# A change to a kernel

A Trainium2 kernel in raw Bass. Each change is traced through the code before it is run; then its result is given, and at the end why.

## The inputs

From the reference program:

~~~python
kernel_name = 'mk_macaron_d1_jaxref_r4_75b678'
_drawn_inputs = setup_inputs
def setup_inputs(seed: int=0):
    np.random.seed(seed)
    _w = jnp.asarray
    def _L0_attn_setup():
        import jax, jax.numpy as jnp
        import numpy as np
        D_MODEL = 256
        D_K = 256
        B = 4
        T = 512
        key = jax.random.key(seed)
        k_x, k_q, k_k, k_v = jax.random.split(key, 4)
        s = 1.0 / np.sqrt(D_MODEL)
        return {'x': jax.random.normal(k_x, (B, T, D_MODEL), dtype=jnp.float32), 'Wq': jax.random.normal(k_q, (D_MODEL, D_K), dtype=jnp.float32) * s, 'Wk': jax.random.normal(k_k, (D_MODEL, D_K), dtype=jnp.float32) * s, 'Wv': jax.random.normal(k_v, (D_MODEL, D_K), dtype=jnp.float32) * s}
    _L0_attn_in = _L0_attn_setup()
    def _L0_ffn_setup():
        import jax, jax.numpy as jnp
        import numpy as np
        BLOCK = 16
        _GRID = jnp.array([0.0, 0.5, 1.0, 1.5, 2.0, 3.0, 4.0, 6.0], dtype=jnp.float32)
        _MID = jnp.array([0.25, 0.75, 1.25, 1.75, 2.5, 3.5, 5.0], dtype=jnp.float32)
        def fp4_quant_dequant(x):
            shape = x.shape
            xb = x.reshape(shape[:-1] + (shape[-1] // BLOCK, BLOCK))
            scale = jnp.max(jnp.abs(xb), axis=-1, keepdims=True) / 6.0
            scale = jnp.maximum(scale, jnp.float32(1e-12))
            xn = xb / scale
            idx = jnp.searchsorted(_MID, jnp.abs(xn))
            q = _GRID[idx] * jnp.sign(xn) * scale
            return q.reshape(shape)
        def fp4_linear(x, w):
            xq = fp4_quant_dequant(x)
            wq = fp4_quant_dequant(w)
            return jnp.einsum('bsk,nk->bsn', xq, wq)
        key = jax.random.key(seed)
        k1, k2, k3, k4 = jax.random.split(key, 4)
        H, I = (256, 704)
        x = jax.random.normal(k1, (4, 1024, H), dtype=jnp.float32)
        w_gate = jax.random.normal(k2, (I, H), dtype=jnp.float32) * 0.02
        w_up = jax.random.normal(k3, (I, H), dtype=jnp.float32) * 0.02
        w_down = jax.random.normal(k4, (H, I), dtype=jnp.float32) * 0.02
        return {'x': x, 'w_gate': w_gate, 'w_up': w_up, 'w_down': w_down}
    _L0_ffn_in = _L0_ffn_setup()
    _d = {'L0_attn_x': _L0_attn_in['x'], 'L0_attn_Wq': _L0_attn_in['Wq'], 'L0_attn_Wk': _L0_attn_in['Wk'], 'L0_attn_Wv': _L0_attn_in['Wv'], 'L0_ffn_w_gate': _L0_ffn_in['w_gate'], 'L0_ffn_w_up': _L0_ffn_in['w_up'], 'L0_ffn_w_down': _L0_ffn_in['w_down']}
    _x0 = _d['L0_attn_x']
    _d['L0_attn_x'] = jax.random.normal(jax.random.fold_in(jax.random.key(seed), 1), (4, 2048, 256), dtype=_x0.dtype)
    del _x0
    return _d
def setup_inputs(seed=0):
    import zlib
    import numpy as np
    out = dict(_drawn_inputs(seed))
    spreads = {}
    factors = {}
    for name, (base, spread) in spreads.items():
        noise = np.random.default_rng([zlib.crc32(name.encode()), seed]).standard_normal(out[name].shape)
        drawn = base * np.exp(spread * noise) if base else spread * noise
        out[name] = jnp.asarray(drawn.astype(out[name].dtype))
    for name, factor in factors.items():
        out[name] = (out[name] * factor).astype(out[name].dtype)
    return out
~~~

## The kernel

This version passes the check below. Parts that the changes do not touch are left out, as marked.

~~~python
import concourse.bass as bass
from concourse import mybir
from contextlib import ExitStack
def macaron_block_kernel(nc, x_in, wq_in, wk_in, wv_in, wg_in, wu_in, wd_in, out):
    f32, f16, bf16, i32, i16 = (mybir.dt.float32, mybir.dt.float16, mybir.dt.bfloat16, mybir.dt.int32,
                                mybir.dt.int16)
    ALU, ACT, AX = mybir.AluOpType, mybir.ActivationFunctionType, mybir.AxisListType
    P = 128
    B, T, D = x_in.shape
    F = wg_in.shape[0]
    NT = B * T // P
    TB = T // P
    NP = NT // 2
# ... lines 14 to 45 left out
    with ctx:
        def sb(name, shape, dt):
            return ctx.enter_context(nc.sbuf_tensor(name, shape, dt))
        def sem(name):
            return ctx.enter_context(nc.semaphore(name))
        x_sb = sb("x_sb", [P, NT * D], f32)
# ... lines 52 to 128 left out
        hsp2 = carve(4 * HB, f16)
        hsh, hsl = hsp2[:, 0:2 * HB], hsp2[:, 2 * HB:4 * HB]
        hmx, hpw, hin = (carve(2) for _ in range(3))
        hfc = [carve(2) for _ in range(2)]
        assert at[0] <= pT_late
        hT = [carve(2 * F, f16) for _ in range(4)]
        at[0] = x_end
        wn = carve(RT * D, i16)
        wq16 = carve(2 * RT * D, f16)
        d_raw = carve(2 * F)
        dy = carve(2 * F)
        dn = carve(2 * F, i16)
        FW = F + FR
        dq16 = carve(2 * 2 * FW, f16).rearrange("p (l t f) -> p l t f", l=2, t=2)
        wq_raw, wk_raw, wv_raw = (carve(KT * D) for _ in range(3))
        wqT, wkT = (carve(KT * D) for _ in range(2))
        NB1, NB2 = RT * XB, 2 * HB
        wam, wsc, wri, wsp, wsd = (carve(NB1) for _ in range(5))
        wsh, wsl = (carve(NB1, f16) for _ in range(2))
        dam, dsc, dri, dsp, dsd = (carve(NB2) for _ in range(5))
        dsh, dsl = (carve(NB2, f16) for _ in range(2))
        am = carve(5)
        gam = carve(4)
        gpw = carve(4)
        gin = carve(4)
        gup = carve(4)
        mam, mgm, mpw, min_, mup = (carve(1) for _ in range(5))
        ones = carve(P)
        peak = [carve(2) for _ in range(4)]
        assert at[0] <= keys_end
        at[0] = keys_end
        w_raw = carve(RT * D)
        wy = carve(RT * D)
        ps = ctx.enter_context(nc.psum_tensor("ps", [P, 8, 512], f32))
        psf = ps.rearrange("p a c -> p (a c)")
        ps_gate, ps_up = ([psf[:, 1536 * u + F * k:1536 * u + F * (k + 1)] for u in range(2)] for k in range(2))
        GU_CUTS = (0, 512, 1024, 2 * F)
        ps_dn = [ps[:, 6 + u, 0:D] for u in range(2)]
        ps_m = ps[:, 7, :]
        ps_s = ps[:, 0:6, :].rearrange("p a c -> p (a c)")
        ps_o = [ps[:, k, 0:D] for k in (6, 2, 7)]
        ps_a, ps_b = ps[:, 7, :], ps[:, 5, :]
        ps_a0 = [ps[:, k, :] for k in (1, 2, 4, 5)]
        ld_gate, ld_mid, ld_up, ld_down, ld_q, ld_k, ld_v = (
            sem(f"loaded_{n}") for n in ("gate", "gate_and_up", "up", "down", "q", "k", "v"))
        ld_gate_b = sem("loaded_gate_second_part")
        ld_x = [sem(f"loaded_x{k}") for k in range(4)]
        consts_made = sem("consts_made")
        id_zeroed = sem("id_zeroed")
        w_amax, w_col, w_gmax = sem("w_amax"), sem("w_col"), sem("w_gmax")
        w_tr, w_peak = sem("columns_transposed"), sem("column_maxima")
        d_qhi = sem("wd_q_hi")
        w_floor, w_pow, w_inv, w_cst = sem("w_floor"), sem("w_pow"), sem("w_inv"), sem("w_cst")
        w_s, w_rin, w_y, w_n, w_c, w_g, w_sp, w_sd, w_sh, w_sl, w_q = (
            sem("w_" + n) for n in ("scale", "rin", "y", "cells", "codes", "g", "sp", "sd", "shi", "slo", "q"))
        d_amax, d_s, d_rin, d_y, d_n, d_c, d_g, d_sp, d_sd, d_sh, d_sl, d_q = (
            sem("wd_" + n) for n in ("amax", "scale", "rin", "y", "cells", "codes", "g", "sp", "sd", "shi", "slo", "q"))
        w_T, d_T = [sem(f"w_T{k}_landed") for k in range(3)], sem("wd_T_landed")
        qk_tr, qk_ev, m_done, m_amax, m_pow, m_inv, m_up, m_hi, m_lo, m_raw = (
            sem("m_" + n) for n in ("qk_transposed", "qk_evacuated", "product", "amax", "pow", "inv", "up",
                                    "hi", "lo", "copied"))
        v_hi, m_floor = sem("wv_hi"), sem("m_floor")
        x_mean, x_sqs, x_ve, x_rstd, x_nr, x_z, x_amax, x_s, x_rin, x_sd, x_sh, x_sl, x_y, x_n, x_c, x_g, x_q = (
            sem("x_" + n) for n in ("mean", "squares", "var_eps", "rstd", "mean_rstd", "z", "amax", "scale", "rin", "sd",
                                    "shi", "slo", "y", "cells", "codes", "g", "q"))
        x_T = [sem(f"x_T{k}_landed") for k in range(2)]
        g_mm, u_mm = sem("gate_product"), sem("up_product")
        h_silu, h_h, h_amax, h_s, h_rin, h_mx, h_pw, h_in = (
            sem("h_" + n) for n in ("silu", "h", "amax", "scale", "rin", "max", "pow", "inv"))
        h_y, h_n, h_c, h_g, h_sp, h_sd, h_sh, h_sl, h_q = (
            sem("h_" + n) for n in ("y", "cells", "codes", "g", "sp", "sd", "shi", "slo", "q"))
        h_T = [sem(f"h_T{k}_landed") for k in range(4)]
        d_mm, h_fc, res = sem("down_product"), sem("res_factor"), sem("res_added")
        z_bn, z_stat, z_ve, z_rs, z_ru, z_nu, z_nm, z_z, z_hi, z_lo = (
            sem("z_" + n) for n in ("bn", "stats", "var_eps", "rstd", "rstd_up", "rstd_down", "mean_rstd", "z", "hi", "lo"))
        aux_mm, aux_hi, aux_lo = sem("aux_product"), sem("aux_hi"), sem("aux_lo")
        s_mm, s_mask, s_cmax, s_max, s_bias = (sem(n) for n in ("scores", "scores_masked", "chunk_max", "scores_max", "exp_bias"))
        p_exp, p_hi, p_lo = sem("exp_done"), sem("prob_hi"), sem("prob_lo")
        pT_hi, pT_lo = ({c: sem(f"prob_{n}_landed_{c}") for c in P_CAP} for n in ("hi", "lo"))
        z_T, pv = sem("z_T_landed"), sem("pv_product")
        o_rec, o_fac, o_add = sem("rowsum_inverse"), sem("out_factor"), sem("attention_added")
        keys_z, keys_v = sem("keys_z_copied"), sem("keys_v_copied")
        stored = sem("stored")
        def blocks(v, tiles, n):
            return v.rearrange("p (t j b) -> p t b j", t=tiles, j=BL)
        W_PIECES = ((0, 4), (4, 8), (8, RT))
        def w_views(k):
            t0, t1 = W_PIECES[k]
            a, b, c0, c1 = t0 * D, t1 * D, t0 * XB, t1 * XB
            return t1 - t0, slice(a, b), slice(c0, c1)
        PEAKS = ((1, 4, 2, slice(0, P + FR)), (1, 3, 2, slice(FR, 2 * P)), (2, 6, 2, slice(0, 2 * P)),
                 (1, 6, 1, slice(0, P)))
        def peak_row(r, columns):
            return ps[0:1, PEAKS[r][1], columns]
        def peak_all(r):
            n, bank, columns, _ = PEAKS[r]
            return ps[:, bank, columns * P:columns * P + n]
        def col(v, c, rows=P):
            return v[0:rows, c:c + 1]
        SCORES_FIRST = (1, 4, 5, 6, 7, 8)
        X_SLOT = (7, 9, 11, 13)
        FIRST, END = LAG, TB + LAG
        def has_scores(s, last):
            return not (last and s >= TB)
        def has_next(s, last):
            return not (last and s // GT >= NG - 1)
        Z_EARLY = 3
        Z_PAIR = [NP - 24 + 8 * g for g in range(Z_EARLY)]
        def tail_pairs(first, n):
            return n if first else 26
        Z_SLOT = (0, GT - 1, 2 * GT, 3 * GT)
        def z_group(b, s, last=False):
            if s % TB not in Z_SLOT:
                return None
            k = s // TB * NG + Z_SLOT.index(s % TB)
            g = b * NG + k + 2
            return g if g >= Z_EARLY and not (last and k >= NG - 2) else None
        def n_chunks(i):
            return i % TB // GT + 1
        def blocks_in(i, c):
            return min(GT, i + 1 - c * GT)
        def chunks_before(i):
            return sum(n_chunks(k) for k in range(i))
        def aux_first(s):
            return s % TB not in (0, 2)
        def scores_first(s):
            return s % TB in SCORES_FIRST
        def aux_bank(s):
            return ps_b if s % TB < 2 * GT and s % 2 else ps_a
        NCHUNK = chunks_before(TB)
        def color(i):
            i %= TB
            return (1, 3)[i] if i < 2 else i % 3
        def landed(b, i):
            b, i = (b + i // TB, i % TB)
            same = [k for k in range(TB) if color(k) == color(i)]
            return (b * len(same) + (same.index(i) + 1)) * 16
        def before(b, i):
            same = [k for k in range(TB) if color(k) == color(i)]
            at = same.index(i % TB)
            return b * TB + same[at - 1] if at else (b - 1) * TB + same[-1]
        def out_bank(b, i):
            if b == B - 1 and i % TB == TB - 1:
                return 2
            return 1 if i % TB in (0, 2) else 0
        def added_before(b, i):
            q = b * TB + i - 1
            while q >= 0 and out_bank(q // TB, q % TB) != out_bank(b, i):
                q -= 1
            return q
        def score_base(i):
            i %= TB
            return (0, 2 if n_chunks(i) == NG else 3)[i % 2]
        def chunk_order(i):
            n = n_chunks(i)
            return [2, 3, 0, 1] if n == NG and score_base(i) else list(range(n))
        EXP_FIRST = {TB - 4: 3, TB - 3: 0, TB - 2: 2, TB - 1: 0}
        def key_slot(c, i):
            return NS - 1 if c == 0 and i % TB < GT else c
        def next_slot(s):
            nxt = s % TB // GT + 1
            return (NS - 1, 0) if nxt == NG else (nxt, nxt % 2)
        x_dram = x_in.rearrange("b (t p) d -> p (b t) d", p=P)
        o_dram = out.rearrange("b (t p) d -> p (b t) d", p=P)
        block = ctx.enter_context(nc.Block())
        def quad(qd, w):
# ... lines 295 to 305 left out
        def sp_pair(gp, odd, first=False, x2=True, free=None):
# ... lines 307 to 313 left out
        def load_x(eng, p):
            eng.dma_start(x_sb[:, p * 2 * D:(p + 1) * 2 * D].rearrange("p (t d) -> p t d", d=D),
# ... lines 316 to 323 left out
        def sp_store(p):
            nc.sync.wait_ge(res, p * 2 + (NT + 2))
            nc.sync.dma_start(o_dram[:, bass.ds(p * 2, 2), :],
                              x_sb[:, bass.ds(p * (2 * D), 2 * D)].rearrange("p (t d) -> p t d", d=D)
                              ).then_inc(stored, 16)
# ... lines 329 to 345 left out
            for k in range(KT):
                nc.sync.dma_start(zT[:, k, :, 0:GW], zT[:, k, :, (NS - 1) * GW:NS * GW]).then_inc(keys_z, 16)
        def sp_keys_v(b):
            nc.sync.wait_ge(aux_lo, (NG * b + 1) * GT)
            if b:
                nc.sync.wait_ge(pv, b * TB)
            nc.sync.dma_start(vs[:, 0:GT, :, :], vs[:, (NS - 1) * GT:NS * GT, :, :]).then_inc(keys_v, 16)
        def sp_p_T(b, i, pl):
            w, c = (i + 1) * P, color(i)
            nc.sync.wait_ge((p_hi, p_lo)[pl], b * TB + i + 1)
            if before(b, i) >= 0:
                nc.sync.wait_ge(pv, before(b, i) + 1)
            nc.sync.dma_start_transpose(pT[c][pl][:, 0:i + 1, :], pq[i % 2][pl][:, 0:w]).then_inc((pT_hi, pT_lo)[pl][c], 16)
        wr = w_raw.rearrange("p (t k) -> p t k", k=D)
        G1 = FT * P
        def sp_load_w(sp):
            for t0, t1, ld in ((0, 3, ld_gate), (3, FT, ld_gate_b)):
                sp.dma_start(wr[:, t0:t1, :], wg_in[t0 * P:t1 * P, :].rearrange("(t p) k -> p t k", p=P)).then_inc(ld, 16)
            sp.dma_start(wr[0:FR, FT, :], wg_in[G1:F, :]).then_inc(ld_mid, 16)
            sp.dma_start(wr[FR:P, FT, :], wu_in[0:P - FR, :]).then_inc(ld_mid, 16)
            sp.dma_start(wr[:, FT + 1:RT, :], wu_in[P - FR:F, :].rearrange("(t p) k -> p t k", p=P)).then_inc(ld_up, 16)
        @block.sync
        def _(sp):
            sp_load_w(sp)
            sp.dma_start(d_raw.rearrange("p (t k) -> p t k", t=2),
                         wd_in.rearrange("(t p) k -> p t k", p=P)).then_inc(ld_down, 16)
            sp.dma_start(wv_raw.rearrange("p (t k) -> p t k", t=KT),
                         wv_in.rearrange("(t p) k -> p t k", p=P)).then_inc(ld_v, 16)
            load_x(sp, 2)
            load_x(sp, 3)
            sp_w_T(0)
            sp_x_T(0, 0)
            sp_w_T(1)
            sp_w_T(2)
            sp_x_T(1, 1)
            load_x(sp, 4)
            load_x(sp, 5)
            sp.wait_ge(d_qhi, 2)
            sp.wait_ge(d_q, 2)
            for t in range(2):
                for pl, c0, c1, w in ((0, 0, FW, WD_HI), (1, 0, FW, WD_LO), (0, FR, F, WD_HI_SHIFTED)):
                    sp.dma_start_transpose(wdT[:, w:w + (c1 - c0) // P, t * P:(t + 1) * P], dq16[:, pl, t, c0:c1]
                                           ).then_inc(d_T, 16)
                if t == 0:
                    sp_x_T(2, 0)
            for k in range(NP):
                if k < NP - 2:
                    sp_pair(k, k % 2, first=(k == 0), x2=(k > 0))
                    if k + 6 < NP:
                        load_x(sp, k + 6)
                else:
                    sp_h_T(2 * k - 1, (2 * k - 1) % 4)
                    sp_h_T(2 * k, 2 * k % 4)
                for pl in range(2):
                    if k - 8 - pl in Z_PAIR:
                        sp_z_T(Z_PAIR.index(k - 8 - pl), (pl,))
            sp_h_T(NT - 1, 3)
            sp_z_T(Z_EARLY - 1)
            sp_keys_z(0)
            for q in range(NT):
                b, s = q // TB, q % TB
                g = q // GT + 2
                made = z_group(b, s - 1, b == B - 1) if s else None
                due = made is not None and made % NG != 1
                if due:
                    sp_z_T(made, (0,))
                sp_p_T(b, s, 0)
                sp_p_T(b, s, 1)
                if due:
                    sp_z_T(made, (1,))
                if s == TB - 2 and b < B - 1:
                    sp_z_T(g)
                    sp_keys_z(b + 1)
                if s == 2:
                    sp_keys_v(b)
                for n in range(2):
                    if b == B - 1 and s == X_SLOT[n] + 4:
                        sp_x_T(NP + n, n)
            for k in range(NP + 2):
                if k < NP:
# ... lines 426 to 433 stand in the diff
            g.wait_ge(x_sqs, q + 1)
            g.tensor_tensor(xve, xsq[par], eps_col[:, GT:GT + 2], ALU.add).then_inc(x_ve, 1)
        def pool_x_root(q):
            g = nc.gpsimd
            g.wait_ge(x_ve, q + 1)
            if not isinstance(q, int) or q >= 1:
                g.wait_ge(x_z, q)
            g.tensor_tensor(xr, xve, half_neg[:, 0:2], ALU.pow).then_inc(x_rstd, 1)
        def pool_x_shift(q, par):
            g = nc.gpsimd
            g.wait_ge(x_rstd, q + 1)
            g.tensor_tensor(xnr, xnm[par], xr, ALU.mult).then_inc(x_nr, 1)
        def pool_x_rstd(q, par):
            pool_x_var(q, par)
            pool_x_root(q)
            pool_x_shift(q, par)
        def pool_x_y(q):
            g = nc.gpsimd
            g.wait_ge(x_rin, q + 1)
            if not isinstance(q, int) or q >= 1:
                g.wait_ge(x_n, q)
            g.tensor_tensor(xy.rearrange("p (t j b) -> p t b j", t=2, j=BL),
                            xz.rearrange("p (t b j) -> p t b j", t=2, j=BL),
                            xri.rearrange("p (t b) -> p t b", t=2).unsqueeze(3).to_broadcast([P, 2, XB, BL]),
                            ALU.mult).then_inc(x_y, 1)
        def pool_h_y(n, u):
            g = nc.gpsimd
            g.wait_ge(h_rin, n + 1)
            if not isinstance(n, int) or n >= 2:
                g.wait_ge(h_n, n - 1)
            g.tensor_tensor(hy[u].rearrange("p (j b) -> p b j", j=BL), h[u].rearrange("p (b j) -> p b j", j=BL),
                            hri[u].unsqueeze(2).to_broadcast([P, HB, BL]), ALU.mult).then_inc(h_y, 1)
        def pool_z_rstd(g):
            nc.gpsimd.wait_ge(z_stat, g + 1)
            nc.gpsimd.tensor_tensor(zve, zmv.rearrange("p (t c) -> p t c", c=2)[:, :, 1], eps_col[:, 0:GT],
                                    ALU.add).then_inc(z_ve, 1)
            nc.gpsimd.wait_ge(z_ve, g + 1)
            nc.gpsimd.tensor_tensor(zrs, zve, half_neg[:], ALU.pow).then_inc(z_rs, 1)
            nc.gpsimd.wait_ge(z_rs, g + 1)
            if g >= 1:
                nc.gpsimd.wait_ge(z_z, g)
            nc.gpsimd.tensor_tensor(zru, zrs, x_up[:], ALU.mult).then_inc(z_ru, 1)
        def pool_z_shift(g):
            nc.gpsimd.tensor_tensor(znu, zrs, x_down[:], ALU.mult).then_inc(z_nu, 1)
            nc.gpsimd.wait_ge(z_nu, g + 1)
            nc.gpsimd.tensor_tensor(znm, zmv.rearrange("p (t c) -> p t c", c=2)[:, :, 0], znu, ALU.mult).then_inc(z_nm, 1)
        def pool_z_lo(g):
            nc.gpsimd.wait_ge(z_hi, g + 1)
            if not isinstance(g, int) or g >= 1:
                nc.gpsimd.wait_ge(z_T, g * (32 * KT))
            nc.gpsimd.tensor_tensor(zq[1], zf, zq[0], ALU.subtract).then_inc(z_lo, 1)
        def pool_p_lo(b, i):
            k, w, q = i % 2, (i % TB + 1) * P, b * TB + i
            nc.gpsimd.wait_ge(p_hi, q + 1)
            nc.gpsimd.wait_ge(p_exp, q + 1)
            if not isinstance(q, int) or q >= 2:
                nc.gpsimd.wait_ge(pT_lo[color(i - 2)], landed(b, i - 2))
            nc.gpsimd.tensor_tensor(pq[k][1][:, 0:w], prob[:, 0:w], pq[k][0][:, 0:w], ALU.subtract).then_inc(p_lo, 1)
        def pool_slot(b, s, last=False):
            made, to_make = z_group(b, s - 1, last) if s else None, z_group(b, s + 1, last)
            if made is not None:
                pool_z_lo(made)
            if has_scores(s, last):
                pool_p_lo(b, s)
            if to_make is not None:
                pool_z_rstd(to_make)
            for q in range(4):
                if last and s == X_SLOT[q]:
# ... lines 502 to 507 stand in the diff
                pool_x_var(gp + 4, odd)
            if z1:
                pool_z_lo(1)
            pool_h_y(2 * gp + 1, 1)
            if x3:
                pool_x_y(gp + 3)
            if x4:
                pool_x_root(gp + 4)
                pool_x_shift(gp + 4, odd)
        def pool_pair(gp, odd, x3=True, x4=True, z1=False):
            static = isinstance(gp, int)
            if x4 and not static:
                pool_x_var(gp + 4, odd)
            pool_h_y(2 * gp, 0)
            if x4:
                if static:
                    pool_x_var(gp + 4, odd)
                pool_x_root(gp + 4)
            if z1:
                pool_z_lo(1)
            pool_h_y(2 * gp + 1, 1)
            if x3:
                pool_x_y(gp + 3)
            if x4:
                pool_x_shift(gp + 4, odd)
        @block.gpsimd
        def _(pool):
            g = nc.gpsimd
            g.memset(am, 0.0)
            g.memset(half_neg[:], -0.5)
            g.memset(eps_col[:, 0:GT], LN_EPS)
            g.memset(eps_col[:, GT:GT + 2], LN_EPS * D)
            g.memset(x_up[:], X_UP)
            g.memset(x_down[:], -X_UP)
            g.memset(ones, 1.0)
            g.memset(id16[:], 0.0)
            g.memset(id32[:], 0.0)
            g.memset(mask[:], 0.0).then_inc(id_zeroed, 1)
            pool.wait_ge(id_zeroed, 1)
            for v in (id16[:], id32[:]):
                g.affine_select(out=v, in_=v, compare_op=ALU.not_equal, fill=1.0, base=0, pattern=[[-1, P]],
                                channel_multiplier=1)
            g.affine_select(out=mask[:], in_=mask[:], compare_op=ALU.is_ge, fill=NEG, base=0, pattern=[[-1, P]],
                            channel_multiplier=1).then_inc(consts_made, 1)
            pool_x_rstd(0, 0)
            pool_x_y(0)
            pool_x_rstd(1, 1)
            pool_x_y(1)
            pool_x_rstd(2, 0)
            pool_x_y(2)
            pool_x_rstd(3, 1)
            for first in PHASES:
                if first == ATTENTION:
                    for s in range(FIRST):
                        pool_slot(0, s)
                    for b in range(B - 1):
                        for s in range(FIRST, END):
                            pool_slot(b, s)
                    for s in range(FIRST, END):
                        pool_slot(B - 1, s, last=True)
# ... lines 568 to 578 stand in the diff
                            pool_z_shift(g)
        def act_hold_wait(k):
            nc.scalar.activation(act_wait_holder[:, k:k + 1], half_neg[:, 0:1], ACT.Copy)
        def act_load_table(function):
            nc.scalar.activation(act_wait_holder[:, 2:3], half_neg[:, 0:1], function)
        def act_x_mean(q, p, par):
            if isinstance(q, int) and q >= 2:
                nc.scalar.wait_ge(x_nr, q - 1)
            for t in range(2):
                i = nc.scalar.activation(xjunk[t], x_sb[:, bass.ds((p * 2 + t) * D, D)], ACT.Copy, scale=-1.0 / D,
                                         accum_out=xnm[par][:, t:t + 1])
            i.then_inc(x_mean, 1)
        def act_x_squares(q, p, par):
            nc.scalar.wait_ge(x_mean, q + 1)
            if not isinstance(q, int) or q >= 2:
                nc.scalar.wait_ge(x_ve, q - 1)
            if not isinstance(q, int):
                act_hold_wait(0)
            for t in range(2):
                i = nc.scalar.activation(xjunk[2 + t], x_sb[:, bass.ds((p * 2 + t) * D, D)], ACT.Square,
                                         bias=xnm[par][:, t:t + 1], accum_out=xsq[par][:, t:t + 1])
            i.then_inc(x_sqs, 1)
        def act_x_z(q, p):
            nc.scalar.wait_ge(x_nr, q + 1)
            if not isinstance(q, int) or q >= 1:
                nc.scalar.wait_ge(x_y, q)
            if not isinstance(q, int):
                act_hold_wait(1)
            for t in range(2):
                i = nc.scalar.activation(xz[:, t * D:(t + 1) * D], x_sb[:, bass.ds((p * 2 + t) * D, D)], ACT.Identity,
                                         bias=col(xnr, t), scale=col(xr, t))
            i.then_inc(x_z, 1)
        def act_x_n(q):
            nc.scalar.wait_ge(x_y, q + 1)
            if not isinstance(q, int) or q >= 1:
                nc.scalar.wait_ge(x_c, q)
            nc.scalar.activation(xn, xy, ACT.Copy, scale=CELLS / (CODE * Z_DOWN), bias=-0.5).then_inc(x_n, 1)
        def act_silu(n, u):
            nc.scalar.wait_ge(g_mm, n + 1)
            if not isinstance(n, int) or n >= 2:
                nc.scalar.wait_ge(h_h, n - 1)
            nc.scalar.activation(sg[u], ps_gate[u], ACT.Silu,
                                 scale=cst[:, C_G:C_G + 1]).then_inc(h_silu, 1)
        def act_h_n(n, u):
            nc.scalar.wait_ge(h_y, n + 1)
            if not isinstance(n, int) or n >= 2:
                nc.scalar.wait_ge(h_c, n - 1)
            nc.scalar.activation(hn[u], hy[u], ACT.Copy, scale=CELLS, bias=-0.5).then_inc(h_n, 1)
        def act_h_c(n, u):
            nc.scalar.wait_ge(h_n, n + 1)
            if not isinstance(n, int) or n >= 2:
                nc.scalar.wait_ge(h_q, n - 1)
            nc.scalar.activation(hc[u], hn[u], ACT.Copy, scale=0.25 * CODE, bias=0.125 * CODE).then_inc(h_c, 1)
        def act_h_fc(gp, odd):
            nc.scalar.wait_ge(h_pw, gp + 1)
            if not isinstance(gp, int) or gp >= 2:
                nc.scalar.wait_ge(res, 2 * gp - 2)
            nc.scalar.activation(hfc[odd], hpw, ACT.Identity, scale=cst[:, C_D:C_D + 1]).then_inc(h_fc, 1)
        def act_x_c(q):
            nc.scalar.wait_ge(x_n, q + 1)
            nc.scalar.wait_ge(x_q, q)
            nc.scalar.activation(xc, xn, ACT.Copy, scale=0.25 * CODE, bias=0.125 * CODE).then_inc(x_c, 1)
        def act_edge_pair(gp, p, odd, start=None, x2=True, x3=True, x4=True, z1=False, loaded=None):
            a = 2 * gp
            if loaded is not None:
                nc.scalar.wait_ge(ld_x[2 + odd], loaded)
            if not (isinstance(gp, int) and gp == 0):
                act_silu(a, 0)
            if start != 0:
                act_h_n(a - 1, 1)
            if x4:
                act_x_mean(gp + 4, p + 4, odd)
            if start != 0:
                act_h_c(a - 1, 1)
            if x4:
                act_x_squares(gp + 4, p + 4, odd)
            act_silu(a + 1, 1)
            if z1:
                act_load_table(ACT.Exp)
            if x2:
# ... lines 659 to 692 left out
        def act_z(g, half):
# ... lines 694 to 696 left out
            for t in range(2 * half, 2 * half + 2):
                i = nc.scalar.activation(zf.rearrange("p (k t c) -> p t k c", k=KT, t=GT)[:, t],
                                         x_sb[:, (g * GT + t) * D:(g * GT + t + 1) * D].rearrange("p (k c) -> p k c", k=KT),
# ... lines 700 to 764 left out
        def _(act):
# ... lines 766 to 820 left out
            for first in PHASES:
# ... lines 822 to 824 left out
                if first:
                    act_load_table(ACT.Silu)
                    act.wait_ge(p_lo, NT)
                act_edge_pair(first, 0, 0, start=0, loaded=None if first else 32)
                act_edge_pair(first + 1, 1, 1, start=1, loaded=None if first else 32)
                with act.Fori(0, (NP - 2 - tail_pairs(first, 4)) // 2) as i:
                    act_pair(i * 2 + (first + 2), i * 2 + 2, 0, loaded=None if first else i * 16 + 48)
                    act_pair(i * 2 + (first + 3), i * 2 + 3, 1, loaded=None if first else i * 16 + 48)
                for k in range(NP - tail_pairs(first, 4), NP):
# ... lines 834 to 949 left out
        def dve_res(gp, odd, u, tile):
            V.wait_ge(d_mm, 2 * gp + u + 1)
            V.wait_ge(h_fc, gp + 1)
            xs_ = x_sb[:, bass.ds(tile * D, D)]
            V.scalar_tensor_tensor(xs_, ps_dn[u], hfc[odd][:, u:u + 1], xs_, ALU.mult, ALU.add).then_inc(res, 1)
# ... lines 955 to 1058 left out
        def dve_z_bn(g, col, half):
            for t in range(2 * half, 2 * half + 2):
                i = V.bn_stats(zst[:, 6 * t:6 * t + 6], x_sb[:, bass.ds(col + t * D, D)])
# ... lines 1062 to 1076 left out
        def dve_z(g, col):
# ... lines 1078 to 1081 left out
            for t in range(GT):
                i = V.tensor_scalar(zf.rearrange("p (k t c) -> p t k c", k=KT, t=GT)[:, t],
                                    x_sb[:, bass.ds(col + t * D, D)].rearrange("p (k c) -> p k c", k=KT),
# ... lines 1085 to 1114 left out
        def dve_attention_add(b, i, col):
# ... lines 1116 to 1122 left out
            xs = x_sb[:, bass.ds(col, D)]
# ... lines 1124 to 1173 left out
        def _(dve):
# ... lines 1175 to 1401 left out
            for first in PHASES:
# ... lines 1403 to 1417 left out
                with dve.Fori(0, (NP - 2 - tail_pairs(first, 6)) // 4) as i:
                    for j in range(4):
                        dve_pair(i * 4 + (first + 2 + j), i * 2 + (first // 2 + 1 + j // 2), i * 4 + (2 + j), j % 2)
                for k in range(NP - tail_pairs(first, 6), NP):
# ... lines 1422 to 1426 left out
                    for g in range(0 if first else Z_EARLY):
                        if k == Z_PAIR[g]:
                            if g == 0:
                                dve.wait_ge(res, Z_EARLY * GT)
# ... lines 1431 to 1439 left out
                dve_res(first + NP - 2, 0, 0, NT - 4)
                dve_h_g(n - 1, 1)
                dve_h_q(first + NP - 1, 1, (n // 4 - 1, 1))
                for j in range(3, 0, -1):
                    dve_res(first + NP - (j + 1) // 2, j <= 2, j % 2, NT - j)
# ... lines 1445 to 1450 left out
        def pe_down(n, qd, w, fill=0):
            qd, w = quad(qd, w)
            if not isinstance(n, int) or n >= 2:
                nc.tensor.wait_ge(res, n - 1)
# ... lines 1455 to 1473 left out
        def pe_pair(gp, qd, par, start=None):
            for u in range(2):
                n, k = 2 * gp + u, None if start is None else 2 * start + u
                pe_gate_up(gp, qd, par, u, k)
                if k == 4:
# ... lines 1479 to 1481 left out
                    else:
                        nc.tensor.wait_ge(o_add, NT)
                if k == 5 and gp < NP:
                    nc.tensor.wait_ge(m_raw, 1)
                if k == 5 and gp >= NP:
                    nc.tensor.wait_ge(o_add, NT + 1)
# ... lines 1488 to 1536 left out
        def pe_slot(b, s, last=False):
            g, q, t, i = b * NG + s // GT, b * TB + s, s - LAG, s % TB
            def aux():
                if has_next(s, last):
                    a = (g + 1) * GT + s % GT
                    if s == 0:
                        nc.tensor.wait_ge(res, NT)
# ... lines 1544 to 1577 left out
        def pe_attention(pe):
# ... lines 1579 to 1583 left out
            for s in range(FIRST, END):
                pe_slot(B - 1, s, last=True)
                if s == END - 3:
                    pe.wait_ge(p_exp, NT)
# ... lines 1588 to 1592 left out
        def _(pe):
# ... lines 1594 to 1621 left out
            for first in PHASES:
# ... lines 1623 to 1637 left out
                with pe.Fori(0, (NP - 8) // 2) as i:
# ... lines 1639 to 1643 left out
                if not first:
                    pe.wait_ge(h_h, NT - 1)
                    pe_aux(0, 0, NS - 1, ps_a0[0])
                pe_down(n - 4, n // 4 - 1, 0)
                if not first:
                    pe_aux(1, 1, NS - 1, ps_a0[1])
                    pe.wait_ge(h_h, NT)
# ... lines 1651 to 1672 left out
~~~

## The check

Each version is built for the chip and then run in the instruction-level simulator with its race detector on. The run must end, and the outputs must be finite and agree with the reference within bounds. A version can fail by a data race, a semaphore race, a deadlock, NaN or inf, wrong values, a read of memory that it has not written, or a refusal by the build. The simulator fills memory that was never written with NaN and refuses most reads of bytes that still belong to an earlier tile.

## Change 1, to the kernel above

~~~diff
--- before.py
+++ after.py
@@ -426,8 +426,8 @@
                     sp_pair(NP + k, k % 2, first=(k == 0), x2=(k < NP - 2), free=NT if k == 0 else None)
                 if k == NP:
                     sp_h_T(2 * NT - 1, 3)
-                if k >= 2:
-                    sp_store(k - 2)
+            for p in range(NP - 4, NP):
+                sp_store(p)
             sp.wait_ge(stored, 16 * NP)
         def pool_x_var(q, par):
             g = nc.gpsimd
@@ -502,6 +502,10 @@
                     pool_x_rstd(NP + q, q % 2)
                 if last and q < 3 and s == X_SLOT[q] + 2:
                     pool_x_y(NP + q)
+        def pool_store(p):
+            nc.gpsimd.wait_ge(res, p * 2 + (NT + 2))
+            nc.gpsimd.dma_start(o_dram[:, p * 2:p * 2 + 2, :],
+                                x_sb[:, p * 2 * D:(p * 2 + 2) * D].rearrange("p (t d) -> p t d", d=D)).then_inc(stored, 16)
         def pool_edge_pair(gp, odd, x3=True, x4=True, z1=False):
             pool_h_y(2 * gp, 0)
             if x4:
@@ -568,11 +572,13 @@
                     continue
                 pool_edge_pair(first, 0)
                 pool_edge_pair(first + 1, 1)
-                with pool.Fori(0, (NP - 2 - tail_pairs(first, 4)) // 2) as i:
+                with pool.Fori(0, (NP - 2 - tail_pairs(first, NP - 4)) // 2) as i:
                     pool_pair(i * 2 + (first + 2), 0)
                     pool_pair(i * 2 + (first + 3), 1)
-                for k in range(NP - tail_pairs(first, 4), NP):
+                for k in range(NP - tail_pairs(first, NP - 4), NP):
                     pool_pair(first + k, k % 2, x3=(k < NP - 3), x4=(k < NP - 4))
+                    if first:
+                        pool_store(k - 4)
                     for g in range(0 if first else Z_EARLY):
                         if k == Z_PAIR[g] + 3:
                             pool_z_rstd(g)
~~~

### Trace

1. Hunks in order.
 - SP, second FFN phase: `sp_store(k - 2)` leaves the `range(NP + 2)` loop. A new loop stores only p = NP-4..NP-1 afterwards. It touches `res`, `stored`, `x_sb` and `o_dram`.
 - `pool_store(p)` is new: a wait on `res`, then a DMA of tiles 2p and 2p+1 issued from gpsimd, `stored` += 16.
 - Pool loop: `tail_pairs(first, 4)` becomes `tail_pairs(first, NP - 4)` in both the `Fori` bound and the Python range. Under `if first:`, `pool_store(k - 4)` follows each unrolled pair.

2. Sizes. B=4, T=2048 and D=256 give NT=64, TB=16, NP=32. `tail_pairs` returns n when `first` is nonzero and 26 otherwise.
 - Phase first=0: (32-2-26)//2 = 2 trips, pairs 2..5, then k=6..31. This is unchanged, and `if first:` emits no store.
 - Second FFN phase: the lines at `sp_pair(NP + k, ...)` put its base at first=NP. (30-28)//2 = 1 trip gives pairs 2 and 3, then k=4..31. With edge pairs 0 and 1 that is all 32 pairs, once each. Parity also holds: the Fori body passes 0 for pair 2 and 1 for pair 3, and k%2 continues.

3. Coverage of the output. Pool stores p = 0 (k=4), p = 12 (k=16), p = 27 (k=31). SP stores 28, 29, 30, 31. No pair is missed or doubled. Slices: p=0 gives tiles 0:2 and columns 0:512; p=27 gives tiles 54:56 and columns 13824:14336. Source and destination are both [128, 2, 256] f32. There is no cast or transpose and both sides are SBUF/DRAM, so a gpsimd DMA is legal. The last dimension is contiguous.

4. The final wait. `sp.wait_ge(stored, 16 * NP)` is 512. Increments: 28x16 = 448 from Pool plus 4x16 = 64 from SP, which is 512. Do two DMA streams on one semaphore make a wait that different increments can meet? The Trainium skill's page "DMA: Bandwidth & Descriptors" warns that an intermediate threshold can pass on another DMA's engine completions. Here the only printed wait is the full total, which no subset of the increments reaches. All 32 stores must have landed.

5. Is the value read by `pool_store` final? The wait is `res >= p*2 + NT + 2`. The first phase gives 64 residual increments; the second adds one per tile in order. For p=0 the wait is 66, which means tiles 0 and 1 are done. For p=12 it is 90, tiles 24 and 25. For p=27 it is 120, tiles 54 and 55. `dve_res` attaches `.then_inc(res, 1)` to the `scalar_tensor_tensor` that writes `x_sb`, so the count means completion. Its final calls write NT-4..NT-1 in order, and no printed line writes a tile of `x_sb` after its second residual. The other accesses to those columns in this phase, `act_x_mean`, `act_x_squares` and `act_x_z`, only read. The RAW edge is closed.

6. Can Pool block on `res` in a cycle? After pair k it waits for the residual of pair k-4. DVE's code after its loop leaves tiles 60..63 (pairs 30 and 31), so its pair bodies run about two pairs behind; the body of `dve_pair` is left out. PE likewise ends with `pe_down(n - 4, ...)`, a lag of four tiles.
 - k=4: Pool has finished `pool_h_y(2*gp + 1, 1)` of pair 4, which waited for `h_rin` from DVE's pair 4. By the lag, the residual of pair 0 belongs to DVE pair 2, already passed or supplied from products Pool has finished feeding.
 - k=16: it needs pair 12, DVE pair 14.
 - k=31: it needs pair 27, DVE pair 29.
 The down product of pair k-4 needs h of that pair and, by PE order, gate products up to about pair k-2. Their x input came from `pool_x_y(gp + 3)` in Pool pair k-5. Nothing on that chain needs Pool pair k+1, so no cycle is found.

7. Changed order in Pool. Pairs 2..27 now have an int `gp`, so `pool_x_var(gp + 4)` moves from before `pool_h_y(2*gp, 0)` to after it, while ACT still runs the register form.
 - Deadlock question, at k=10: Pool's h_y of tile 20 waits for `h_rin`. Does that need `x_ve` of x pair 14? ACT's `act_x_squares` for q waits `x_ve >= q - 1`, i.e. x_var(q-2), from an earlier Pool pair. Of Pool's steps, ACT's h_n for the preceding tile waits only for that tile's h_y. `pool_x_root` already stood after the first h_y. So x_var may come later without closing a loop.
 - Race question: `xsq[par]` is rewritten by squares(q) only after `x_ve >= q - 1`, an explicit wait in the register form too, so an inference from h_y is not needed. `xve` is rewritten on Pool after root(q-1), whose `x_rstd` the preceding `pool_x_shift` waited for. `xr` is guarded by `x_z >= q`.
 - `act_x_mean` has no `x_nr` wait with a register q. The Pool reader of `xnm[par]` is shift(q-2), and `act_x_z(q-2)` waits `x_nr >= q-1`. Its position in `act_pair` is left out, but the hunk keeps shift as the last step of its pair, so this order did not change.

8. Static limits. x_y is issued for k<29: q = NP+k+3, at most 63. x_var is issued for k<28: at most 63. Both match the old tail, and the x rows of edge pairs 0 and 1 are unaffected. The int conditions `q >= 1` and `n >= 2` all hold at 36 and above, so the static form drops no wait.

9. Waits removed from SP. `sp_store(k - 2)` made SP wait for `res >= 2k + 62` before going on to pair k+1. Could an `hT` or x transpose have leaned on this? The bodies of `sp_pair` and `sp_h_T` are left out. However, the first phase runs the same `sp_pair(k, k % 2, ...)` for k<NP-2 with no store between calls, followed by direct `sp_h_T` calls, with the same four hT slots. `free=NT` still guards k=0. The printed evidence points to the helpers carrying their own waits. At k=NP `sp_h_T(2 * NT - 1, 3)` remains, and it precedes SP's four stores, so the stores for tiles 62 and 63 do not block the transpose they need.

10. Neighbours of the new DMA on Pool. It only reads `x_sb`, and the next Pool instructions write `hy`, `xve`, `xr` and the like, so nothing overwrites its source. Each DMA is 128x2 runs of 1 KiB, small in descriptors. The skill's SBUF page says descriptor writing may stall while VectorE holds the shared port; that is delay, with no ordering lost. Pool DMA scratch is reserved apart from usable SBUF, and no allocation grows.

11. Weighing. The riskiest new access is Pool's read of `x_sb` beside DVE's residual writes, closed by `nc.gpsimd.wait_ge(res, p * 2 + (NT + 2))`. The remaining doubt is in the left-out SP helper waits and the left-out DVE and ACT pair bodies. The expectation is a clean run with unchanged values.

Verdict before the run: it passes the check (chance of passing: 85 in 100).

### Result

The version failed with a semaphore race.

~~~text
SemaphoreRace: SP (I-1200) increments semaphore 244:stored from 448 to 464 and is not ordered after Pool (I-15291)'s wait for it >= 448, which can be met by Pool (I-2281) (incremented it to 16), Pool (I-2299) (incremented it to 32), Pool (I-2317) (incremented it to 48), Pool (I-2335) (incremented it to 64), Pool (I-2353) (incremented it to 80), Pool (I-2371) (incremented it to 96), Pool (I-2389) (incremented it to 112), Pool (I-2407) (incremented it to 128), Pool (I-2425) (incremented it to 144), Pool (I-2443) (incremented it to 160), Pool (I-2461) (incremented it to 176), Pool (I-2479) (incremented it to 192), Pool (I-2497) (incremented it to 208), Pool (I-2515) (incremented it to 224), Pool (I-2533) (incremented it to 240), Pool (I-2551) (incremented it to 256), Pool (I-2569) (incremented it to 272), Pool (I-2587) (incremented it to 288), Pool (I-2605) (incremented it to 304), Pool (I-
~~~

## Trying a fix

The message names Pool (I-15291), waiting for `stored` >= 448, and SP (I-1200), raising it from 448 to 464; its list of Pool increments is cut. The printed Pool code has no wait on `stored`, so this wait is likely added at the block's end for Pool's DMAs: `pool_store` runs for pairs 0 to 27, and 28 x 16 = 448. SP's loop over `range(NP - 4, NP)` raises the same semaphore. Its first store waits only for `res` >= 122, which does not show that Pool's stores landed, so SP's 16 could replace one of Pool's. Step 4 weighed only the final 512. SP's increments must follow the 28 that Pool's wait counts. One SP wait for 448 before that loop supplies this and needs no further semaphore, whereas `stored` already has number 244.

~~~diff
--- before.py
+++ after.py
@@ -427,4 +427,5 @@
                 if k == NP:
                     sp_h_T(2 * NT - 1, 3)
+            sp.wait_ge(stored, 16 * (NP - 4))
             for p in range(NP - 4, NP):
                 sp_store(p)
~~~

Before the new wait only Pool raises `stored`, so 448 needs all 28 of its stores, and SP's four increments follow them. The final 512 still counts everything. A cycle is unlikely: the wait stands after `sp_h_T(2 * NT - 1, 3)`, and Pool's last store needs `res` >= 120, which needs none of SP's stores. What remains is a fault in left-out helpers that the first message hid, such as reliance on the removed `res` waits. Chance of passing: 86 in 100.

The patched version stopped with an error in the simulator.

~~~text
RuntimeError: Attempt to update semaphore #244 stored but it's being used by a software dma
~~~

### A second try, on top of the first

The first try's ordering answered the race, but its patch fell short: it left two kinds of DMA on one semaphore. The new message says that semaphore 244, `stored`, is updated while a software DMA uses it. `pool_store` issues its DMA from `nc.gpsimd`, which the Trainium skill's page "DMA: Bandwidth & Descriptors" calls software descriptor generation. `sp_store` issues from `nc.sync`, which is hardware generation, and increments the same `stored`. Waiting for 448 does not change who updates it, so no order of the two can help. Pool's 28 stores need a semaphore that only they increment, with 28 x 16 = 448; SP's four keep `stored`, with 4 x 16 = 64. SP then waits for both totals at the end, and the wait of the first try goes. This keeps both sets of stores where the change put them.

~~~diff
--- before.py
+++ after.py
@@ -209,5 +209,5 @@
         o_rec, o_fac, o_add = sem("rowsum_inverse"), sem("out_factor"), sem("attention_added")
         keys_z, keys_v = sem("keys_z_copied"), sem("keys_v_copied")
-        stored = sem("stored")
+        stored, pool_stored = sem("stored"), sem("pool_stored")
         def blocks(v, tiles, n):
             return v.rearrange("p (t j b) -> p t b j", t=tiles, j=BL)
@@ -427,8 +427,8 @@
                 if k == NP:
                     sp_h_T(2 * NT - 1, 3)
-            sp.wait_ge(stored, 16 * (NP - 4))
             for p in range(NP - 4, NP):
                 sp_store(p)
-            sp.wait_ge(stored, 16 * NP)
+            sp.wait_ge(pool_stored, 16 * (NP - 4))
+            sp.wait_ge(stored, 16 * 4)
         def pool_x_var(q, par):
             g = nc.gpsimd
@@ -507,5 +507,5 @@
             nc.gpsimd.wait_ge(res, p * 2 + (NT + 2))
             nc.gpsimd.dma_start(o_dram[:, p * 2:p * 2 + 2, :],
-                                x_sb[:, p * 2 * D:(p * 2 + 2) * D].rearrange("p (t d) -> p t d", d=D)).then_inc(stored, 16)
+                                x_sb[:, p * 2 * D:(p * 2 + 2) * D].rearrange("p (t d) -> p t d", d=D)).then_inc(pool_stored, 16)
         def pool_edge_pair(gp, odd, x3=True, x4=True, z1=False):
             pool_h_y(2 * gp, 0)
~~~

Only Pool raises `pool_stored`, so its wait for 448 can be met by its own 28 stores alone, and `stored` reaches 64 only through SP's four. That closes both messages, and the two final waits cover all 32 stores. The new cost is one more semaphore: `stored` is number 244 of 256, so room is likely but not certain. A fault in left-out helpers also remains possible. Chance of passing: 84 in 100.

The patched version passed the check.

The run confirms that with separate semaphores the check passes; the patched version was not run on a chip. It cures the fault and gives up nothing of the change. "No order of the two can help" claims too much: the run shows only that the one order tried, SP's updates after Pool's 28, was refused. "Pool's 28 stores need a semaphore that only they increment" is too narrow: what the message rules out is sharing it with SP's updates. That the builder adds Pool's wait stays a guess.

## Why change 1 failed

Two rules decide the case. For a wait for at least a count, an increment that the wait did not count and that could replace one that it counted is safe only if it is ordered after the wait or after the increments that it counted; SP's first store was ordered after neither. The second rule comes from the first try's run: the simulator refuses an update from elsewhere to a semaphore that a software DMA is using, and SP's wait for Pool's 28 stores did not make the sharing legal.

Before the change SP issued all the output stores, so one engine's hardware DMAs alone raised `stored`, and neither rule was touched.

Chip harm is unclear. The Trainium skill's page "DMA: Bandwidth & Descriptors" says a shared count can pass early on another DMA's completions. SP's wait for the full total still covered every output store, and what follows Pool's wait is not printed.

The trace in hindsight. Step 4 went wrong: "Here the only printed wait is the full total, which no subset of the increments reaches." That arithmetic holds for SP's wait, 448 + 64 = 512. The step assumed that the printed waits are all the waits, and so dismissed the shared-semaphore warning that it had just cited.

The printed code showed a visible novelty: the change gave `stored` a second issuing engine, with no order between `pool_store(27)` and `sp_store(28)`. That was reason to doubt the sharing, although Pool's wait for 448 appears only in the message.

Step 3 judged that "a gpsimd DMA is legal" from the transfer alone. It did not ask whether a software DMA may share its semaphore with SP's hardware DMAs; the patched version no longer shares it. Step 10 looked for overwritten data and did not ask whether a wait outside the printed code follows Pool's DMAs. Step 11 placed the main risk in the read of `x_sb`, which no message mentions. The counts in steps 2, 3, 5 and 8 recount correctly.

To carry over. When a change moves some DMAs to another issuing engine, check whether both engines now increment one semaphore. A wait outside the printed source may count one engine's share, even where the only written wait is for the full total; the increments that it does not count must then be ordered after it or after those that it counted. Where one engine's DMAs are software DMAs and the other's are hardware DMAs, give each engine its own semaphore: the simulator refused the sharing here even with such an order.
